# A change to a kernel

A Trainium2 kernel in raw Bass. Each change is traced through the code before it is run; then its result is given, and at the end why.

## The inputs

From the reference program:

~~~python
kernel_name = 'mk_cond_resid_d4_seqx_r4_0da226'
~~~

The reference program's inputs, by name, type and shape:

~~~text
x: float32 [2, 1024, 256]
cond_64: float32 [2, 64]
fside_16xSxS_0: float32 [16, 1024, 1024]
mask_BxS_bf1: bool [2, 1024]
mask_BxS_bk0: bool [2, 1024]
L0_cond_g_norm: float32 [256]
L0_cond_Wq: float32 [256, 1024]
L0_cond_Wkv: float32 [256, 128]
L0_cond_q_scale: float32 [64]
L0_cond_k_scale: float32 [64]
L0_cond_null_attn_bias: float32 [16]
L0_cond_w0: float32 [1, 256]
L0_cond_b0: float32 [256]
L0_cond_g0: float32 [256]
L0_cond_w1: float32 [256, 256]
L0_cond_b1: float32 [256]
L0_cond_g1: float32 [256]
L0_cond_w2: float32 [256, 16]
L0_cond_b2: float32 [16]
L0_cond_Wout: float32 [1024, 256]
L0_cond_g_out: float32 [256]
L1_cond_g_in: float32 [256]
L1_cond_null_attn_bias: float32 [16]
L1_cond_Wq: float32 [256, 1024]
L1_cond_Wkv: float32 [256, 128]
L1_cond_Wo: float32 [1024, 256]
L1_cond_g_out: float32 [256]
L2_cond_wt: float32 [8, 256]
L2_cond_wg: float32 [8, 64]
L2_cond_w_gate: float32 [8, 256, 128]
L2_cond_w_up: float32 [8, 256, 128]
L2_cond_w_down: float32 [8, 128, 256]
L2_cond_sw_gate: float32 [256, 256]
L2_cond_sw_up: float32 [256, 256]
L2_cond_sw_down: float32 [256, 256]
L3_cond_wt: float32 [8, 256]
L3_cond_wg: float32 [8, 64]
L3_cond_w_gate: float32 [8, 256, 128]
L3_cond_w_up: float32 [8, 256, 128]
L3_cond_w_down: float32 [8, 128, 256]
L3_cond_sw_gate: float32 [256, 256]
L3_cond_sw_up: float32 [256, 256]
L3_cond_sw_down: float32 [256, 256]
~~~

## The kernel

This version passes the check below. Parts that the changes do not touch are left out, as marked.

~~~python
import concourse.bass as bass
from concourse import mybir
from contextlib import ExitStack
F32 = mybir.dt.float32
F16 = mybir.dt.float16
I32 = mybir.dt.int32
U8 = mybir.dt.uint8
ALU = mybir.AluOpType
ACT = mybir.ActivationFunctionType
AX = mybir.AxisListType.X
P = 128
B, S, D = 2, 1024, 256
H, DH = 16, 64
INNER = H * DH
TILES = S // P
KC = D // P
HU = 4
# ... lines 18 to 20 left out
UW = HU * DH
E, M = 8, 128
# ... lines 23 to 27 left out
WS = 256.0
# ... lines 29 to 31 left out
TAB = S + P
# ... lines 33 to 43 left out
    def tile(self, n):
        return (n // (UNITS * HU)) % TILES
# ... lines 46 to 55 left out
def model(nc, a, out):
    plan = Plan()
    N = plan.steps
    ctx = ExitStack()
    with ctx:
# ... lines 61 to 76 left out
        v_s = [sb(f"v_s{i}", [P, B * TILES, 2, DH], F16) for i in range(2)]
        q_a = sb("q_a", [P, 2, HU * P], F16)
        q_b = sb("q_b", [P, 2, HU * P], F16)
        q_n = sb("q_n", [P, UW])
        q_sq = sb("q_sq", [P, UW])
        q_ss = sb("q_ss", [P, HU])
        q_r = sb("q_r", [P, HU])
        xt = sb("xt", [P, 2, 2, B, KC, P], F16)
        xn = sb("xn", [P, B, D])
        st6 = sb("st6", [P, B, 6])
        mv = sb("mv", [P, B, 2])
        rstd = sb("rstd", [P, B])
        k_d = sb("k_d", [P, B, 2 * DH])
        k_sq = sb("k_sq", [P, B, DH])
        k_ss = sb("k_ss", [P, B])
        k_r = sb("k_r", [P, B])
# ... lines 93 to 96 left out
        neg_null = sb("neg_null", [P, 2, HU])
# ... lines 98 to 106 left out
        ot_hi = sb("ot_hi", [P, UW], F16)
        ot_lo = sb("ot_lo", [P, UW], F16)
        y_acc = sb("y_acc", [P, B, D])
# ... lines 110 to 114 left out
        ident = sb("ident", [P, P])
        mhalf = sb("mhalf", [P, 16])
        k_scale = sb("k_scale", [P, DH])
# ... lines 118 to 124 left out
        kn_a = sb("kn_a", [P, 2], F16)
        kn_b = sb("kn_b", [P, 2], F16)
# ... lines 127 to 133 left out
        b2_sb = sb("b2_sb", [H, 1])
# ... lines 135 to 139 left out
        rh = moe_w[:, 0:2048].rearrange("p (k n) -> p k n", k=TILES)
        re = moe_w[:, 2048:4096].rearrange("p (k n) -> p k n", k=TILES)
        rht = moe_w[:, 4096:6144].rearrange("p (c k n) -> p c k n", c=KC, k=TILES)
        rvec = moe_w[:, 6144:7424].rearrange("p (v n) -> p v n", v=5)
        tab = biased[0:H, :, :].rearrange("p a n -> p (a n)")[:, 0:TAB]
# ... lines 145 to 173 left out
            at += size
        sc = [pb(f"sc{i}", [P, S]) for i in range(2)]
# ... lines 176 to 185 stand in the diff
                    x_st x_rs xn xt xt_hi xt_lo kv kv_act kv_r kv_d kv_v k_dup kt k_hi k_lo
                    d_null p_null denom r_den o_null o_raw o_n ot ot_hi ot_lo y y_acc
                    y_st y_rs y_n x_new""")
        f = sems("moe", """xt xt_hi xt_lo logit shifted exp comb gu tenth leaky h h_hi h_lo down y out""")
# ... lines 190 to 210 left out
        for i, pre in ((0, "L2_cond_"), (1, "L3_cond_")):
# ... lines 212 to 217 left out
            jobs.append(([(a[pre + "w_down"].rearrange("e m n -> m e n"), 0, (E, D))],
                         [(*ends("down"), 0, 2048)], None, 0))
            jobs.append(([(a[pre + "sw_gate"].rearrange("(k p) m -> p k m", p=P), 0, (KC, SM)),
                          (a[pre + "sw_up"].rearrange("(k p) m -> p k m", p=P), 512, (KC, SM)),
# ... lines 222 to 228 stand in the diff
            for hi, lo, at, size in ends_:
                step = min(PIECE, per) if gain is not None else PIECE
                for c in range(0, size, step):
                    w = min(step, size - c)
                    pieces.append((jn, hi[:, c:c + w], lo[:, c:c + w], at + c, w, gain,
                                   (at + c) // per if gain is not None else 0))
            job_end.append(len(pieces))
        stage_value = []
        so_far = [0, 0]
# ... lines 238 to 243 stand in the diff
            for src, at_, (c, n_) in jobs[jn][0]:
                eng.dma_start(stage[:, jn % 2, at_:at_ + c * n_].rearrange("p (c n) -> p c n", c=c),
                              src).then_inc(s_stage[jn % 2], 16)
# ... lines 247 to 262 left out
        NU = N // HU
        U0 = NU // 2
        STEP_N = UNITS * HU
# ... lines 266 to 268 left out
        def _(sp):
# ... lines 270 to 273 left out
            sp.dma_start(b2_sb[:, :], a["L0_cond_b2"].rearrange("(h a) -> h a", a=1)).then_inc(s_in["w2"], 16)
            load_job(sp, 2)
            sp.wait_ge(setup["tab"], 2)
            sp.wait_ge(setup["pad"], 1)
            for hg in range(HG):
                dst = bass.AP(table.tensor, hg * HU * P * (TAB + P), [[P * (TAB + P), HU], [TAB + P + 1, P], [1, TAB]])
                sp.dma_start(dst, tab[hg * HU:(hg + 1) * HU, :].unsqueeze(1).to_broadcast([HU, P, TAB]))\
                    .then_inc(table_in[hg], 16)
            n_jobs = 3
            for g in range(STEPS * HG):
                load_bias(sp, g)
                if n_jobs < 10 and g % 2 == 1:
                    load_job(sp, n_jobs)
                    n_jobs += 1
            for jn in range(n_jobs, len(jobs)):
                load_job(sp, jn)
            for ch in range(CHUNKS):
# ... lines 291 to 296 left out
        def _(pool):
            gp = nc.gpsimd
            chain = [0]
            def link(ins):
                chain[0] += 1
                ins.then_inc(pool_chain, 1)
                pool.wait_ge(pool_chain, chain[0])
            gp.memset(mhalf[:, :], -0.5).then_inc(setup["mhalf"], 1)
            link(gp.memset(ident[:, :], 0.0))
            gp.affine_select(out=ident[:, :], in_=ident[:, :], compare_op=ALU.not_equal, fill=1.0, base=0,
                             pattern=[[-1, P]], channel_multiplier=1).then_inc(setup["ident"], 1)
            link(gp.iota(rel_i[:, :], [[-P, TILES]], base=S - 1, channel_multiplier=-1))
            gp.tensor_copy(rel_f[:, :], rel_i[:, :]).then_inc(setup["rel"], 1)
            gp.memset(tab[:, S:TAB], NEG).then_inc(setup["pad"], 1)
            gp.memset(kn_b[:, :], 0.0).then_inc(setup["kn0"], 1)
            gp.memset(ones64[:, :], 1.0).then_inc(setup["ones"], 1)
# ... lines 313 to 322 left out
            def piece(n):
                jn, hi, lo, at_, w, gain, gc = pieces[n]
# ... lines 325 to 331 left out
                gp.tensor_tensor(lo, src, hi, ALU.subtract).then_inc(job_done, 1)
            split = [0]
# ... lines 334 to 337 left out
            def rel_rstd(r):
                pool.wait_ge(setup["stats"], r + 1)
                link(gp.tensor_scalar(r_rs[:, :], r_mv[:, :, 1], EPS, 0.0, ALU.add, ALU.add))
                gp.tensor_tensor(r_rs[:, :], r_rs[:, :], mhalf[:, 0:TILES], ALU.pow).then_inc(setup["rstd"], 1)
# ... lines 342 to 344 left out
            gp.tensor_scalar(null_r[:, :], null_r[:, :], 1e12, 1.0, ALU.min, ALU.mult).then_inc(setup["nrinv"], 1)
# ... lines 346 to 349 left out
            for n in range(FIRST, LAST):
                m, k = divmod(n, HU)
                for T in range(STEPS):
                    n0 = T * STEP_N
                    if n == n0 - 18:
                        pool.wait_ge(s["x_st"], T + 1)
# ... lines 356 to 362 stand in the diff
                    if n == n0 - 10 and T < TILES:
                        pool.wait_ge(s["kv_d"], T + 1)
                        gp.tensor_copy(k_d[:, :, DH:2 * DH], k_d[:, :, 0:DH]).then_inc(s["k_dup"], 1)
                if k == 1 and 1 <= m <= NU:
# ... lines 367 to 369 left out
                    if u >= 1:
                        pool.wait_ge(s["ot"], u)
# ... lines 372 to 384 stand in the diff
                if at_g == 0 and TILES * HG <= g < STEPS * HG:
                    t = (g // HG) % TILES
# ... lines 387 to 395 left out
                if k == 0 and 1 <= m <= NU:
# ... lines 397 to 400 left out
                    gp.tensor_tensor(denom[:, :], rows[:, u % 2, :], p_null[:, :], ALU.add).then_inc(s["denom"], 1)
# ... lines 402 to 406 left out
                for p_ in range(STEPS * B):
                    T, bt = divmod(p_, B)
                    mu = T * UNITS + (HG - 1) * B + bt
                    if n == HU * (mu + 2):
                        pool.wait_ge(s["y_st"], p_ + 1)
                        link(gp.tensor_scalar(y_rs[:, :], y_mv[:, 1:2], EPS, 0.0, ALU.add, ALU.add))
                        gp.tensor_tensor(y_rs[:, :], y_rs[:, :], mhalf[:, 0:1], ALU.pow).then_inc(s["y_rs"], 1)
                    if n == HU * (mu + 2) + 2:
                        pool.wait_ge(s["y_n"], p_ + 1)
# ... lines 416 to 422 stand in the diff
            for en in range(2 * CHUNKS * EB):
                if split[0] < len(pieces):
                    split_to(split[0] + 1)
# ... lines 426 to 429 left out
        def _(act):
            ac = nc.scalar
            for i, v in enumerate(("w0", "b0", "g0", "b1", "g1")):
                act.dma_start(rvec[:, i, :], bcast(a["L0_cond_" + v], D)).then_inc(s_in["rel"], 16)
            act.dma_start(k_scale[:, :], bcast(a["L0_cond_k_scale"], DH)).then_inc(s_in["head"], 16)
            act.dma_start(q_scale[:, :], bcast(a["L0_cond_q_scale"], DH)).then_inc(s_in["head"], 16)
            for i, pre in ((0, "L0_cond_"), (1, "L1_cond_")):
                act.dma_start(g_in[i][:, :], a[pre + ("g_norm" if i == 0 else "g_in")].rearrange("(k p) -> p k", p=P),
                              allow_slow_non_contiguous=True).then_inc(s_in["head"], 16)
                act.dma_start(g_out[i][:, :], bcast(a[pre + "g_out"], D)).then_inc(s_in["head"], 16)
                act.dma_start(null_b[i][:, :], bcast(a[pre + "null_attn_bias"], H)).then_inc(s_in["head"], 16)
# ... lines 441 to 451 left out
            act.wait_ge(setup["nt"], 1)
            ac.activation(kn_a[:, :], aux[:, 0:2 * P].rearrange("p (l n) -> p l n", l=2)[:, :, 0], ACT.Copy)\
# ... lines 454 to 466 stand in the diff
                    u = plan.unit(i)
                    act.wait_ge(s["biased"], i + 1)
                    if i >= 2:
                        act.wait_ge(s["pt"], plan.groups_done(i - 2))
                    if i % HU == 0 and u >= 2:
                        act.wait_ge(s["denom"], u - 1)
                    ac.activation(probs[:, i % 2, 0:w], biased[:, i % 2, 0:w], ACT.Exp,
                                  bias=neg_max[:, u % 2, i % HU:i % HU + 1], scale=-1.0,
                                  accum_out=rows[:, u % 2, i % HU:i % HU + 1]).then_inc(s["probs"], 1)
                if k == 3 and 0 <= m + 2 < NU:
                    u = m + 2
# ... lines 478 to 484 stand in the diff
                    if u >= 1:
                        act.wait_ge(s["o_null"], u)
                    ac.activation(p_null[:, :], d_null[:, :], ACT.Exp).then_inc(s["p_null"], 1)
                if k == 1 and 0 <= m + 2 < NU:
# ... lines 489 to 497 stand in the diff
                        layer, t = divmod(T, TILES)
                        if n == n0 - 16:
# ... lines 500 to 514 stand in the diff
                                                  scale=1.0 / WS).then_inc(s["kv_act"], 1)
                            ac.activation(v_s[layer][:, t::TILES, 0, :], kv_ps[:, :, DH:2 * DH], ACT.Copy, scale=1.0 / WS)\
                                .then_inc(s["kv_act"], 1)
# ... lines 518 to 529 stand in the diff
                        gi = now[j]
                        nb = plan.groups[gi][2]
                        act.wait_ge(s["pt"], gi + 1)
# ... lines 533 to 538 left out
            def x_hi(cn):
                for kc, bank in enumerate((op, aux)):
                    act.wait_ge(f["xt"], KC * cn + kc + 1)
                    if cn >= 2 and kc == 0:
                        act.wait_ge(f["gu"], EB * (cn - 1))
                    ac.activation(mx_hi[:, cn % 2, kc, :], bank[:, :], ACT.Copy).then_inc(f["xt_hi"], 1)
            def gate_exp(cn):
                act.wait_ge(f["shifted"], cn + 1)
                ac.activation(gl[1][:, :, :], gl[0][:, :, :], ACT.Exp).then_inc(f["exp"], 1)
# ... lines 548 to 564 left out
        def _(dve):
            ve = nc.vector
            chain = [0]
            def link(ins):
                chain[0] += 1
                ins.then_inc(dve_chain, 1)
                dve.wait_ge(dve_chain, chain[0])
# ... lines 572 to 584 left out
            ve.tensor_tensor(kn_b[0:DH, :], aux[0:DH, 0:2 * P].rearrange("p (l n) -> p l n", l=2)[:, :, 0],
                             kn_a[0:DH, :], ALU.subtract).then_inc(setup["nkb"], 1)
            dve.wait_ge(setup["mt"], 1)
# ... lines 588 to 596 left out
            last.then_inc(setup["cb"], 1)
            dve.wait_ge(setup["lg"], 1)
            ve.tensor_scalar(lg_half[:, :, :, :].rearrange("p l b e -> p (l b e)"), op[:, 64:96], 0.5, None, ALU.mult)\
                .then_inc(setup["lgh"], 1)
            dve.wait_ge(s_in["rel"], 5 * 16)
            dve.wait_ge(setup["rel"], 1)
            for k in range(TILES):
                last = ve.scalar_tensor_tensor(rh[:, k, :], rvec[:, 0, :], rel_f[:, k:k + 1], rvec[:, 1, :],
                                               ALU.mult, ALU.add)
            link(last)
            for r in range(2):
# ... lines 608 to 616 stand in the diff
                link(last)
                for k in range(TILES):
                    last = ve.bn_aggr(r_mv[:, k, :], r_st[:, k, :])
                last.then_inc(setup["stats"], 1)
                dve.wait_ge(setup["rstd"], r + 1)
                for k in range(TILES):
                    last = ve.tensor_scalar(rh[:, k, :], rh[:, k, :], r_mv[:, k, 0:1], r_rs[:, k:k + 1],
                                            ALU.subtract, ALU.mult)
# ... lines 625 to 641 stand in the diff
                    u = plan.unit(i)
                    g = i // (2 * HU)
# ... lines 644 to 646 left out
                    if i % HU == 0:
                        dve.wait_ge(s["null"], u + 1)
# ... lines 649 to 659 left out
                if k == 1 and 1 <= m <= NU:
                    u = m - 1
                    dve.wait_ge(s["denom"], u + 1)
                    ve.reciprocal(r_den[:, :], denom[:, :]).then_inc(s["r_den"], 1)
                    dve.wait_ge(s["o_null"], u + 1)
# ... lines 665 to 676 stand in the diff
                    tiles = [bt * TILES + t for bt in range(B)]
                    if n == n0 - 18:
# ... lines 679 to 686 left out
                    if n == n0 - 17:
                        dve.wait_ge(s["x_rs"], T + 1)
                        for bt in range(B):
# ... lines 690 to 711 stand in the diff
                    hg = (u % UNITS) // B
# ... lines 713 to 719 stand in the diff
                    for T in range(STEPS):
                        n0 = T * STEP_N
# ... lines 722 to 740 stand in the diff
                        dve.wait_ge(s["y"], u + 1)
                        if (u % UNITS) // B == 0:
# ... lines 743 to 753 stand in the diff
                    if j < len(now):
                        gi = now[j]
                        nb = plan.groups[gi][2]
                        dve.wait_ge(s["p_hi"], gi + 1)
                        ve.tensor_tensor(p_lo[:, gi % 4, 0:nb * P], tp[gi % 2][:, 0:nb * P],
                                         p_hi[:, gi % 4, 0:nb * P], ALU.subtract).then_inc(s["p_lo"], 1)
                    if j == 0:
                        small()
                if k == 1 and 0 <= m + 2 < U0:
                    u = m + 2
# ... lines 764 to 769 stand in the diff
                    if n == HU * (mu + 2):
                        dve.wait_ge(s["y_acc"], mu + 1)
                        link(ve.bn_stats(y_st[:, :], y_acc[:, bt, :]))
                        ve.bn_aggr(y_mv[:, :], y_st[:, :]).then_inc(s["y_st"], 1)
                    if n == HU * (mu + 2) + 1:
                        dve.wait_ge(s["y_rs"], p_ + 1)
                        ve.tensor_scalar(y_n[:, :], y_acc[:, bt, :], y_mv[:, 0:1], y_rs[:, 0:1],
                                         ALU.subtract, ALU.mult).then_inc(s["y_n"], 1)
            def x_lo(cn):
                for kc, bank in enumerate((op, aux)):
                    dve.wait_ge(f["xt_hi"], KC * cn + kc + 1)
                    ve.tensor_tensor(mx_lo[:, cn % 2, kc, :], bank[:, :], mx_hi[:, cn % 2, kc, :], ALU.subtract)\
                        .then_inc(f["xt_lo"], 1)
            def over_e(t_):
                return t_[:, :].unsqueeze(2).to_broadcast([P, CHUNK, E])
            def gate_shift(cn):
# ... lines 786 to 792 left out
                ve.tensor_tensor(gl[0][:, :, :], gl[2][:, :, :], over_e(gm[0]), ALU.subtract).then_inc(f["shifted"], 1)
# ... lines 794 to 854 left out
        def _(pe):
            te = nc.tensor
            def three(out_, l_hi, l_lo, r_hi, r_lo, first, last):
                te.matmul(out_, l_hi, r_hi, start=first, stop=False)
                te.matmul(out_, l_hi, r_lo, start=False, stop=False)
                return te.matmul(out_, l_lo, r_hi, start=False, stop=last)
# ... lines 861 to 867 left out
            for l in range(2):
                for kc in range(KC):
                    at_ = (l * KC + kc) * E
# ... lines 871 to 874 left out
            for l in range(2):
                for b in range(B):
                    at_ = 64 + (l * B + b) * E
                    last = te.matmul(op[:, at_:at_ + E], cond_b[:, b, :], wg_t[:, l, :], start=True, stop=True)
            last.then_inc(setup["lg"], 1)
            for r in range(2):
                pe.wait_ge(setup["h"], r + 1)
                for kc in range(KC):
                    for k in range(TILES):
                        last = te.transpose(sc[kc][:, k * P:(k + 1) * P], rh[:, k, kc * P:(kc + 1) * P], ident[:, :])
                    last.then_inc(setup["pt"], 1)
                pe.wait_ge(setup["t"], KC * (r + 1))
                if r == 0:
# ... lines 888 to 892 left out
                    last.then_inc(setup["mm"], 1)
                else:
                    pe.wait_ge(s_in["w2"], 2 * 16)
                    for i in range(2):
                        for kc in range(KC):
                            last = te.matmul(tp[i][0:H, :], w2_sb[:, kc, :],
# ... lines 899 to 909 stand in the diff
                bt = plan.unit(n) % B
                nk = plan.tile(n) + 1
                u = plan.unit(n)
                if gi == plan.first_group[n] and h == 0 and u >= 1:
                    pe.wait_ge(s["o_raw"], u)
                if gi == plan.first_group[n] and plan.unit(n) % UNITS == 0 and h == 0:
                    pe.wait_ge(s["kv_v"], plan.unit(n) // UNITS + 1)
                pe.wait_ge(s["p_lo"], gi + 1)
                o_h = op[:, h * DH:(h + 1) * DH]
                for jj in range(nb):
                    j = j0 + jj
                    v_hi = v_s[layer][:, bt * TILES + j, 0, :]
                    v_lo = v_s[layer][:, bt * TILES + j, 1, :]
                    cols = slice(jj * P, (jj + 1) * P)
                    last = three(o_h, p_hi[:, gi % 4, cols], p_lo[:, gi % 4, cols], v_hi, v_lo,
                                 j == 0, j == nk - 1)
# ... lines 926 to 931 stand in the diff
                    bt, h = u % B, i % HU
                    if i == 0:
                        pe.wait_ge(setup["penalty"], 2)
                        pe.wait_ge(setup["mm"], 3)
                    if h == 0:
                        pe.wait_ge(s["q_dup"], u + 1)
                        pe.wait_ge(s["q_lo"], u + 1)
                        if u % UNITS == 0:
                            pe.wait_ge(s["k_lo"], u // UNITS + 1)
                    if i >= 2:
# ... lines 942 to 947 stand in the diff
                        te.matmul(o_, q_a[:, u % 2, cols], k_a[layer][:, bt, c0:c0 + cw], start=True, stop=False)
                        last = te.matmul(o_, q_b[:, u % 2, cols], k_b[layer][:, bt, c0:c0 + cw],
                                         start=False, stop=True)
# ... lines 951 to 987 stand in the diff
                def small():
                    for T in range(STEPS):
# ... lines 990 to 1038 stand in the diff
                now, before = plan.at(n), plan.at(n - 1)
                for j in range(max(1, len(now), len(before))):
                    if j < len(now):
# ... lines 1042 to 1049 left out
                        last.then_inc(s["pt"], 1)
# ... lines 1051 to 1053 left out
                        small()
            def x_t(cn):
# ... lines 1056 to 1063 stand in the diff
                        if kc == 1:
                            pe.wait_ge(f["shifted"], cn)
# ... lines 1066 to 1070 left out
                    last.then_inc(f["xt"], 1)
            def logits(cn):
                layer = cn // CHUNKS
                pe.wait_ge(f["xt_lo"], KC * (cn + 1))
                for i_ in range(CHUNK):
                    cols = slice(i_ * P, (i_ + 1) * P)
# ... lines 1077 to 1098 left out
            def down(en):
# ... lines 1100 to 1107 left out
                for i_ in range(CHUNK):
                    if i_ % 2 == 0 and en >= 1:
                        pe.wait_ge(f["y"], CHUNK * (en - 1) + i_ + 2)
                    cols = slice(i_ * P, (i_ + 1) * P)
# ... lines 1112 to 1134 left out
    for name, value in inputs.items():
# ... lines 1136 to 1143 left out
~~~

## The check

Each version is built for the chip and then run in the instruction-level simulator with its race detector on. The run must end, and the outputs must be finite and agree with the reference within bounds. A version can fail by a data race, a semaphore race, a deadlock, NaN or inf, wrong values, a read of memory that it has not written, or a refusal by the build. The simulator fills memory that was never written with NaN and refuses most reads of bytes that still belong to an earlier tile.

## Change 1, to the kernel above

~~~diff
--- before.py
+++ after.py
@@ -176,10 +176,16 @@
         tp = [pb(f"tp{i}", [P, 512]) for i in range(2)]
         op = pb("op", [P, 512])
         aux = pb("aux", [P, 512])
+        def free_banks(n):
+            return n < N - 4 and all(plan.tile(max(i, 0)) < TILES // 2 for i in range(n + 1, n + 4))
+        def banks(n):
+            if free_banks(n):
+                return aux, sc[n // 2 % 2][:, 512:1024]
+            return aux, aux
         def sems(part, names):
             return {name: sem(part + "_" + name) for name in names.split()}
         setup = sems("setup", """mhalf ident rel kn0 place ones penalty big pad nss nrinv nkd nt nka nkb
-                    mt mtd cb lg lgh stats rstd z exp h pt t mm tab""")
+                    mt mtd cb lg lgh stats rstd z tanh h pt t mm tab""")
         s = sems("attn", """scores bias biased probs
                     pt p_hi p_lo pv
                     q_proj q_sq q_ss q_r q_nd q_na q_t q_hi q_lo q_dup q_null null
@@ -222,7 +228,7 @@
                           (a[pre + "sw_down"].rearrange("(k p) m -> p k m", p=P), 1024, (SM // P, D))],
                          [(*ends("sgate"), 0, 512), (*ends("sup"), 512, 512),
                           (*ends("sdown"), 1024, 512)], None, 0))
-        PIECE = 512
+        PIECE = 256
         pieces = []
         job_end = []
         for jn, (_, ends_, gain, per) in enumerate(jobs):
@@ -238,6 +244,8 @@
         for jn, (loads, *_rest) in enumerate(jobs):
             so_far[jn % 2] += 16 * len(loads)
             stage_value.append(so_far[jn % 2])
+        def kv_acts(T):
+            return 5 * min(T + 1, TILES) + 3 * max(0, T + 1 - TILES)
         def load_job(eng, jn):
             if jn >= 2:
                 eng.wait_ge(job_done, job_end[jn - 2])
@@ -356,7 +364,7 @@
                         link(gp.tensor_scalar(rstd[:, :], mv[:, :, 1], EPS, 0.0, ALU.add, ALU.add))
                         gp.tensor_tensor(rstd[:, :], rstd[:, :], mhalf[:, 0:B], ALU.pow).then_inc(s["x_rs"], 1)
                     if n == n0 - 12 and T < TILES:
-                        pool.wait_ge(s["kv_act"], 3 * (T + 1))
+                        pool.wait_ge(s["kv_act"], kv_acts(T))
                         link(gp.tensor_tensor(k_r[:, :], k_ss[:, :], mhalf[:, 0:B], ALU.pow))
                         gp.tensor_scalar(k_r[:, :], k_r[:, :], 1e12 / WS, 1.0, ALU.min, ALU.mult)\
                             .then_inc(s["kv_r"], 1)
@@ -372,13 +380,11 @@
                     gp.tensor_tensor(o_n[:, :, :], o_raw[:, :, :],
                                      r_den[:, :].unsqueeze(2).to_broadcast([P, HU, DH]), ALU.mult)\
                         .then_inc(s["o_n"], 1)
-                if k == 3 and 0 <= m + 2 < NU:
-                    u = m + 2
-                    pool.wait_ge(s["q_hi"], u + 1)
-                    gp.tensor_copy(q_a[0:DH, u % 2, :], q_b[0:DH, u % 2, :]).then_inc(s["q_dup"], 1)
                 if k == 1 and 0 <= m + 2 < U0:
                     u = m + 2
                     pool.wait_ge(s["q_ss"], u + 1)
+                    if u >= 1:
+                        pool.wait_ge(s["q_nd"], u)
                     link(gp.tensor_tensor(q_r[:, :], q_ss[:, :], mhalf[:, 0:HU], ALU.pow))
                     gp.tensor_scalar(q_r[:, :], q_r[:, :], 1e12 / WS, 1.0, ALU.min, ALU.mult).then_inc(s["q_r"], 1)
                 g, at_g = divmod(n + 8, 2 * HU)
@@ -416,7 +422,7 @@
                         link(gp.tensor_tensor(y_g[:, :], y_n[:, :], g_out[T // TILES][:, :], ALU.mult))
                         x_t = x[:, bt * TILES + T % TILES, :]
                         gp.tensor_tensor(x_t, x_t, y_g[:, :], ALU.add).then_inc(s["x_new"], 1)
-                if k == 1 and split[0] < job_end[9] and n >= 2 * HU * (2 * (pieces[split[0]][0] - 3) + 1):
+                if k == 2 and split[0] < job_end[9] and n >= 2 * HU * (2 * (pieces[split[0]][0] - 3) + 1):
                     split_to(split[0] + 1)
             split_to(job_end[9])
             pool.wait_ge(s["biased"], N)
@@ -454,13 +460,14 @@
                 .then_inc(setup["nka"], 1)
             for r in range(2):
                 act.wait_ge(setup["z"], r + 1)
-                ac.activation(re, rh, ACT.Exp, scale=-1.0).then_inc(setup["exp"], 1)
+                ac.activation(re, rh, ACT.Tanh, scale=0.5).then_inc(setup["tanh"], 1)
                 for kc in range(KC):
                     act.wait_ge(setup["pt"], KC * r + kc + 1)
                     ac.activation(rht[:, kc, :, :].rearrange("p k n -> p (k n)"), sc[kc][:, :], ACT.Copy)\
                         .then_inc(setup["t"], 1)
             for n in range(FIRST, LAST):
                 m, k = divmod(n, HU)
+                first, second = banks(n)
                 i = n + 1
                 if 0 <= i < N:
                     w = P * (plan.tile(i) + 1)
@@ -478,7 +485,9 @@
                     act.wait_ge(s["q_t"], u + 1)
                     if u >= 2:
                         act.wait_ge(s["scores"], HU * (u - 1))
-                    ac.activation(q_b[0:DH, u % 2, :], aux[0:DH, :], ACT.Copy).then_inc(s["q_hi"], 1)
+                    ac.activation(q_b[0:DH, u % 2, :], first[0:DH, :], ACT.Copy).then_inc(s["q_hi"], 1)
+                    act.wait_ge(s["q_hi"], u + 1)
+                    ac.activation(q_a[0:DH, u % 2, :], q_b[0:DH, u % 2, :], ACT.Copy).then_inc(s["q_dup"], 1)
                 if k == 0 and 1 <= m <= NU:
                     u = m - 1
                     act.wait_ge(s["d_null"], u + 1)
@@ -489,9 +498,11 @@
                     u = m + 2
                     act.wait_ge(s["q_proj"], u + 1)
                     if u < U0:
-                        ac.activation(q_sq[:, :], aux[:, 0:UW], ACT.Square).then_inc(s["q_sq"], 1)
-                    else:
-                        ac.activation(q_n[:, :], aux[:, 0:UW], ACT.Copy, scale=DH ** -0.5 / WS).then_inc(s["q_na"], 1)
+                        if u >= 1:
+                            act.wait_ge(s["q_ss"], u)
+                        ac.activation(q_sq[:, :], first[:, 0:UW], ACT.Square).then_inc(s["q_sq"], 1)
+                    ac.activation(q_n[:, :], first[:, 0:UW], ACT.Copy, scale=1.0 if u < U0 else DH ** -0.5 / WS)\
+                        .then_inc(s["q_na"], 1)
                 def small():
                     for T in range(STEPS):
                         n0 = T * STEP_N
@@ -500,15 +511,18 @@
                             act.wait_ge(s["xt"], T + 1)
                             if T >= 2:
                                 act.wait_ge(s["q_proj"], UNITS * (T - 1))
-                            ac.activation(xt[:, T % 2, 0, :, :, :].rearrange("p b c n -> p (b c n)"), aux[:, :], ACT.Copy)\
+                            ac.activation(xt[:, T % 2, 0, :, :, :].rearrange("p b c n -> p (b c n)"), second[:, :], ACT.Copy)\
                                 .then_inc(s["xt_hi"], 1)
                         if n == n0 - 12:
                             act.wait_ge(s["kv"], T + 1)
-                            kv_ps = aux[:, 0:B * 2 * DH].rearrange("p (b n) -> p b n", b=B)
+                            if T >= 1:
+                                act.wait_ge(s["kt"], T)
+                            kv_ps = second[:, 0:B * 2 * DH].rearrange("p (b n) -> p b n", b=B)
                             if layer == 0:
                                 for bt in range(B):
                                     ac.activation(k_sq[:, bt, :], kv_ps[:, bt, 0:DH], ACT.Square,
                                                   accum_out=k_ss[:, bt:bt + 1]).then_inc(s["kv_act"], 1)
+                                ac.activation(k_d[:, bt, 0:DH], kv_ps[:, bt, 0:DH], ACT.Copy).then_inc(s["kv_act"], 1)
                             else:
                                 for i_ in range(2):
                                     ac.activation(k_d[:, :, i_ * DH:(i_ + 1) * DH], kv_ps[:, :, 0:DH], ACT.Copy,
@@ -518,12 +532,12 @@
                         if n == n0 - 8:
                             act.wait_ge(s["kt"], T + 1)
                             ac.activation(k_a[layer][:, :, t * P:(t + 1) * P],
-                                          aux[:, 0:B * P].rearrange("p (b n) -> p b n", b=B), ACT.Copy)\
+                                          second[:, 0:B * P].rearrange("p (b n) -> p b n", b=B), ACT.Copy)\
                                 .then_inc(s["k_hi"], 1)
                     if k == 2 and 0 <= m - 1 < NU:
                         u = m - 1
                         act.wait_ge(s["ot"], u + 1)
-                        ac.activation(ot_hi[:, :], aux[:, 0:UW], ACT.Copy).then_inc(s["ot_hi"], 1)
+                        ac.activation(ot_hi[:, :], second[:, 0:UW], ACT.Copy).then_inc(s["ot_hi"], 1)
                 now = plan.at(n)
                 for j in range(max(1, len(now))):
                     if j < len(now):
@@ -608,9 +622,10 @@
                 if r == 1:
                     dve.wait_ge(setup["mm"], 1)
                     for i in range(2):
-                        last = ve.tensor_tensor(rh[:, 4 * i:4 * i + 4, :],
-                                                sc[i][:, :].rearrange("p (k n) -> p k n", k=4),
-                                                rvec[:, 3, :].unsqueeze(1).to_broadcast([P, 4, D]), ALU.add)
+                        last = ve.scalar_tensor_tensor(rh[:, 4 * i:4 * i + 4, :],
+                                                       sc[i][:, :].rearrange("p (k n) -> p k n", k=4), 0.5,
+                                                       rvec[:, 3, :].unsqueeze(1).to_broadcast([P, 4, D]),
+                                                       ALU.mult, ALU.add)
                     link(last)
                 for k in range(TILES):
                     last = ve.bn_stats(r_st[:, k, :], rh[:, k, :])
@@ -625,17 +640,16 @@
                 link(last)
                 ve.tensor_tensor(rh, rh, rvec[:, 2 + 2 * r, :].unsqueeze(1).to_broadcast([P, TILES, D]), ALU.mult)\
                     .then_inc(setup["z"], 1)
-                dve.wait_ge(setup["exp"], r + 1)
-                link(ve.tensor_scalar(re, re, 1.0, None, ALU.add))
-                link(ve.reciprocal(re, re))
-                ve.tensor_tensor(rh, rh, re, ALU.mult).then_inc(setup["h"], 1)
+                dve.wait_ge(setup["tanh"], r + 1)
+                ve.scalar_tensor_tensor(rh, re, 1.0, rh, ALU.add, ALU.mult).then_inc(setup["h"], 1)
             for i in range(2):
                 dve.wait_ge(setup["mm"], 2 + i)
-                ve.tensor_scalar(tab[:, i * 512:(i + 1) * 512], tp[i][0:H, :], b2_sb[:, 0:1], None, ALU.add)\
+                ve.tensor_scalar(tab[:, i * 512:(i + 1) * 512], tp[i][0:H, :], 0.5, b2_sb[:, 0:1], ALU.mult, ALU.add)\
                     .then_inc(setup["tab"], 1)
             dve.wait_ge(s_in["x"], 16)
             for n in range(FIRST, LAST):
                 m, k = divmod(n, HU)
+                first, second = banks(n)
                 i = n + 2
                 if 0 <= i < N:
                     w = P * (plan.tile(i) + 1)
@@ -665,12 +679,6 @@
                     dve.wait_ge(s["pv"], plan.groups_done(n - 2))
                     ve.tensor_tensor(o_raw[:, :, :], op[:, 0:UW].rearrange("p (h d) -> p h d", h=HU),
                                      o_null[:, :, :], ALU.add).then_inc(s["o_raw"], 1)
-                if k == 2 and 0 <= m + 2 < U0:
-                    u = m + 2
-                    dve.wait_ge(s["q_r"], u + 1)
-                    ve.tensor_tensor(q_n[:, :].rearrange("p (h d) -> p h d", h=HU),
-                                     aux[:, 0:UW].rearrange("p (h d) -> p h d", h=HU),
-                                     q_r[:, :].unsqueeze(2).to_broadcast([P, HU, DH]), ALU.mult).then_inc(s["q_nd"], 1)
                 for T in range(STEPS):
                     n0 = T * STEP_N
                     layer, t = divmod(T, TILES)
@@ -690,22 +698,16 @@
                             last = ve.tensor_scalar(xn[:, bt, :], x[:, tiles[bt], :], mv[:, bt, 0:1],
                                                     rstd[:, bt:bt + 1], ALU.subtract, ALU.mult)
                         last.then_inc(s["xn"], 1)
-                    if n == n0 - 11:
-                        kv_ps = aux[:, 0:B * 2 * DH].rearrange("p (b n) -> p b n", b=B)
-                        dve.wait_ge(s["kv_act"], 3 * (T + 1))
-                        if layer == 0:
-                            dve.wait_ge(s["kv_r"], T + 1)
-                            for bt in range(B):
-                                last = ve.scalar_tensor_tensor(k_d[:, bt, 0:DH], kv_ps[:, bt, 0:DH],
-                                                               k_r[:, bt:bt + 1], k_scale[:, :], ALU.mult, ALU.mult)
-                            last.then_inc(s["kv_d"], 1)
-                        ve.scalar_tensor_tensor(v_s[layer][:, t::TILES, 1, :], kv_ps[:, :, DH:2 * DH], 1.0 / WS,
-                                                v_s[layer][:, t::TILES, 0, :], ALU.mult, ALU.subtract)\
-                            .then_inc(s["kv_v"], 1)
+                    if n == n0 - 11 and layer == 0:
+                        dve.wait_ge(s["kv_r"], T + 1)
+                        for bt in range(B):
+                            last = ve.scalar_tensor_tensor(k_d[:, bt, 0:DH], k_d[:, bt, 0:DH],
+                                                           k_r[:, bt:bt + 1], k_scale[:, :], ALU.mult, ALU.mult)
+                        last.then_inc(s["kv_d"], 1)
                 if k == 3 and 0 <= m + 2 < NU:
                     u = m + 2
                     dve.wait_ge(s["q_hi"], u + 1)
-                    ve.tensor_tensor(q_a[DH:P, u % 2, :], aux[0:DH, :], q_b[0:DH, u % 2, :], ALU.subtract)\
+                    ve.tensor_tensor(q_a[DH:P, u % 2, :], first[0:DH, :], q_b[0:DH, u % 2, :], ALU.subtract)\
                         .then_inc(s["q_lo"], 1)
                 if k == 0 and 0 <= m + 1 < NU:
                     u = m + 1
@@ -713,7 +715,7 @@
                     dve.wait_ge(s["q_null"], u + 1)
                     if u >= 2:
                         dve.wait_ge(s["d_null"], u - 1)
-                    ve.scalar_tensor_tensor(neg_null[:, u % 2, :], aux[:, 0:HU], -1.0,
+                    ve.scalar_tensor_tensor(neg_null[:, u % 2, :], first[:, 0:HU], -1.0,
                                             null_b[u // U0][:, hg * HU:(hg + 1) * HU], ALU.mult, ALU.subtract)\
                         .then_inc(s["null"], 1)
                 def small():
@@ -722,19 +724,25 @@
                         layer, t = divmod(T, TILES)
                         if n == n0 - 16:
                             dve.wait_ge(s["xt_hi"], T + 1)
-                            ve.tensor_tensor(xt[:, T % 2, 1, :, :, :].rearrange("p b c n -> p (b c n)"), aux[:, :],
+                            ve.tensor_tensor(xt[:, T % 2, 1, :, :, :].rearrange("p b c n -> p (b c n)"), second[:, :],
                                              xt[:, T % 2, 0, :, :, :].rearrange("p b c n -> p (b c n)"), ALU.subtract)\
                                 .then_inc(s["xt_lo"], 1)
+                        if n == n0 - 12:
+                            dve.wait_ge(s["kv_act"], kv_acts(T))
+                            kv_ps = second[:, 0:B * 2 * DH].rearrange("p (b n) -> p b n", b=B)
+                            ve.scalar_tensor_tensor(v_s[layer][:, t::TILES, 1, :], kv_ps[:, :, DH:2 * DH], 1.0 / WS,
+                                                    v_s[layer][:, t::TILES, 0, :], ALU.mult, ALU.subtract)\
+                                .then_inc(s["kv_v"], 1)
                         if n == n0 - 8:
                             dve.wait_ge(s["k_hi"], T + 1)
                             cols = slice(t * P, (t + 1) * P)
                             ve.tensor_tensor(k_b[layer][0:DH, :, cols],
-                                             aux[0:DH, 0:B * P].rearrange("p (b n) -> p b n", b=B),
+                                             second[0:DH, 0:B * P].rearrange("p (b n) -> p b n", b=B),
                                              k_a[layer][0:DH, :, cols], ALU.subtract).then_inc(s["k_lo"], 1)
                     if k == 2 and 0 <= m - 1 < NU:
                         u = m - 1
                         dve.wait_ge(s["ot_hi"], u + 1)
-                        ve.tensor_tensor(ot_lo[:, :], aux[:, 0:UW], ot_hi[:, :], ALU.subtract).then_inc(s["ot_lo"], 1)
+                        ve.tensor_tensor(ot_lo[:, :], second[:, 0:UW], ot_hi[:, :], ALU.subtract).then_inc(s["ot_lo"], 1)
                     if k == 3 and 0 <= m - 1 < NU:
                         u = m - 1
                         bt = u % B
@@ -743,11 +751,11 @@
                             T = u // UNITS
                             if T >= 1:
                                 dve.wait_ge(s["y_n"], B * (T - 1) + bt + 1)
-                            ve.tensor_scalar(y_acc[:, bt, :], aux[:, 0:D], 1.0 / WS, None, ALU.mult)\
+                            ve.tensor_scalar(y_acc[:, bt, :], second[:, 0:D], 1.0 / WS, None, ALU.mult)\
                                 .then_inc(s["y_acc"], 1)
                         else:
                             dve.wait_ge(s["y_acc"], u - 1)
-                            ve.scalar_tensor_tensor(y_acc[:, bt, :], aux[:, 0:D], 1.0 / WS, y_acc[:, bt, :],
+                            ve.scalar_tensor_tensor(y_acc[:, bt, :], second[:, 0:D], 1.0 / WS, y_acc[:, bt, :],
                                                     ALU.mult, ALU.add).then_inc(s["y_acc"], 1)
                 now = plan.at(n)
                 for j in range(max(1, len(now))):
@@ -764,6 +772,13 @@
                     dve.wait_ge(s["q_sq"], u + 1)
                     ve.reduce_sum(q_ss[:, :], q_sq[:, :].rearrange("p (h d) -> p h d", h=HU), AX)\
                         .then_inc(s["q_ss"], 1)
+                if k == 2 and 0 <= m + 2 < U0:
+                    u = m + 2
+                    dve.wait_ge(s["q_r"], u + 1)
+                    dve.wait_ge(s["q_na"], u + 1)
+                    q_h = q_n[:, :].rearrange("p (h d) -> p h d", h=HU)
+                    ve.tensor_tensor(q_h, q_h, q_r[:, :].unsqueeze(2).to_broadcast([P, HU, DH]), ALU.mult)\
+                        .then_inc(s["q_nd"], 1)
                 for p_ in range(STEPS * B):
                     T, bt = divmod(p_, B)
                     mu = T * UNITS + (HG - 1) * B + bt
@@ -899,11 +914,14 @@
                                              rht[:, kc, 4 * i:4 * i + 4, :].rearrange("p k n -> p (k n)"),
                                              start=(kc == 0), stop=(kc == KC - 1))
                         last.then_inc(setup["mm"], 1)
-            free = [(setup["nkb"], 1)]
-            def take_aux(*after):
-                for sem_, value in free:
+            free = {0: [], 1: [], 2: [(setup["nkb"], 1)]}
+            def release(b_):
+                for sem_, value in free[b_]:
                     pe.wait_ge(sem_, value)
-                free[:] = after
+            def take(second_, *after):
+                b_ = slot_n // 2 % 2 if second_ and free_banks(slot_n) else 2
+                release(b_)
+                free[b_] = after
             def pv(gi):
                 n, j0, nb = plan.groups[gi]
                 layer, h = plan.layer(n), n % HU
@@ -926,6 +944,8 @@
                 last.then_inc(s["pv"], 1)
             for n in range(FIRST, LAST):
                 m, k = divmod(n, HU)
+                slot_n = n
+                first, second = banks(n)
                 i = n + 3
                 if 0 <= i < N:
                     layer, t, u = plan.layer(i), plan.tile(i), plan.unit(i)
@@ -942,6 +962,9 @@
                         pe.wait_ge(s["biased"], i - 1)
                     cols = slice(h * P, (h + 1) * P)
                     w = P * (t + 1)
+                    if w > 512:
+                        release(i % 2)
+                        free[i % 2] = ()
                     for c0 in range(0, w, 512):
                         cw = min(512, w - c0)
                         o_ = sc[i % 2][:, c0:c0 + cw]
@@ -951,37 +974,38 @@
                     last.then_inc(s["scores"], 1)
                 if k == 3 and 0 <= m + 2 < NU:
                     u = m + 2
-                    take_aux((s["q_lo"], u + 1))
-                    if u >= U0:
-                        pe.wait_ge(s["q_na"], u - U0 + 1)
+                    take(False, (s["q_lo"], u + 1))
+                    pe.wait_ge(s["q_na"], u + 1)
+                    if u < U0:
+                        pe.wait_ge(s["q_nd"], u + 1)
                     for h in range(HU):
-                        last = te.transpose(aux[0:DH, h * P:(h + 1) * P], q_n[:, h * DH:(h + 1) * DH], ident[:, :])
+                        last = te.transpose(first[0:DH, h * P:(h + 1) * P], q_n[:, h * DH:(h + 1) * DH], ident[:, :])
                     last.then_inc(s["q_t"], 1)
                 if k == 0 and 0 <= m + 1 < NU:
                     u = m + 1
                     layer = u // U0
-                    take_aux((s["null"], u + 1))
+                    take(False, (s["null"], u + 1))
                     pe.wait_ge(s["q_dup"], u + 1)
                     if u == 0:
                         pe.wait_ge(setup["big"], 1)
                     for h in range(HU):
                         cols = slice(h * P, (h + 1) * P)
-                        te.matmul(aux[:, h:h + 1], q_a[:, u % 2, cols], kn_a[:, layer:layer + 1], start=True, stop=False)
-                        last = te.matmul(aux[:, h:h + 1], q_b[:, u % 2, cols], kn_b[:, layer:layer + 1],
+                        te.matmul(first[:, h:h + 1], q_a[:, u % 2, cols], kn_a[:, layer:layer + 1], start=True, stop=False)
+                        last = te.matmul(first[:, h:h + 1], q_b[:, u % 2, cols], kn_b[:, layer:layer + 1],
                                          start=False, stop=True)
                     last.then_inc(s["q_null"], 1)
                 if k == 1 and 0 <= m + 2 < NU:
                     u = m + 2
                     layer = u // U0
                     T, hg, bt = u // UNITS, (u % UNITS) // B, u % B
-                    take_aux((s["q_nd"], u + 1) if u < U0 else (s["q_na"], u - U0 + 1))
+                    take(False, (s["q_na"], u + 1), (s["q_sq"], min(u + 1, U0)))
                     if hg == 0:
                         pe.wait_ge(s["xt_lo"], T + 1)
                         if T % TILES == 0:
                             pe.wait_ge(job_done, job_end[3 * layer])
                     for kc in range(KC):
                         cols = slice(hg * UW, (hg + 1) * UW)
-                        last = three(aux[:, 0:UW], xt[:, T % 2, 0, bt, kc, :], xt[:, T % 2, 1, bt, kc, :],
+                        last = three(first[:, 0:UW], xt[:, T % 2, 0, bt, kc, :], xt[:, T % 2, 1, bt, kc, :],
                                      wq[layer][:, 0, kc, cols], wq[layer][:, 1, kc, cols],
                                      kc == 0, kc == KC - 1)
                     last.then_inc(s["q_proj"], 1)
@@ -990,49 +1014,49 @@
                         n0 = T * STEP_N
                         layer, t = divmod(T, TILES)
                         if n == n0 - 16:
-                            take_aux((s["xt_lo"], T + 1))
+                            take(True, (s["xt_lo"], T + 1))
                             pe.wait_ge(s["xn"], T + 1)
                             for bt in range(B):
                                 for kc in range(KC):
                                     at_ = (bt * KC + kc) * P
-                                    last = te.transpose(aux[:, at_:at_ + P], xn[:, bt, kc * P:(kc + 1) * P], ident[:, :])
+                                    last = te.transpose(second[:, at_:at_ + P], xn[:, bt, kc * P:(kc + 1) * P], ident[:, :])
                             last.then_inc(s["xt"], 1)
                         if n == n0 - 12:
-                            take_aux((s["kv_v"], T + 1))
+                            take(True, (s["kv_v"], T + 1))
                             pe.wait_ge(s["xt_lo"], T + 1)
                             if t == 0:
                                 pe.wait_ge(job_done, job_end[3 * layer + 1])
                             for bt in range(B):
                                 for kc in range(KC):
-                                    last = three(aux[:, bt * 2 * DH:(bt + 1) * 2 * DH],
+                                    last = three(second[:, bt * 2 * DH:(bt + 1) * 2 * DH],
                                                  xt[:, T % 2, 0, bt, kc, :], xt[:, T % 2, 1, bt, kc, :],
                                                  wkv[layer][:, 0, kc, :], wkv[layer][:, 1, kc, :],
                                                  kc == 0, kc == KC - 1)
                             last.then_inc(s["kv"], 1)
                         if n == n0 - 8:
-                            take_aux((s["k_lo"], T + 1))
+                            take(True, (s["k_lo"], T + 1))
                             if layer == 0:
                                 pe.wait_ge(s["k_dup"], T + 1)
                             for bt in range(B):
-                                last = te.transpose(aux[:, bt * P:(bt + 1) * P], k_d[:, bt, :], ident[:, :])
+                                last = te.transpose(second[:, bt * P:(bt + 1) * P], k_d[:, bt, :], ident[:, :])
                             last.then_inc(s["kt"], 1)
                     if k == 2 and 0 <= m - 1 < NU:
                         u = m - 1
-                        take_aux((s["ot_lo"], u + 1))
+                        take(True, (s["ot_lo"], u + 1))
                         pe.wait_ge(s["o_n"], u + 1)
                         o_f = o_n[:, :, :].rearrange("p h d -> p (h d)")
                         for cc in range(UW // P):
-                            last = te.transpose(aux[:, cc * P:(cc + 1) * P], o_f[:, cc * P:(cc + 1) * P], ident[:, :])
+                            last = te.transpose(second[:, cc * P:(cc + 1) * P], o_f[:, cc * P:(cc + 1) * P], ident[:, :])
                         last.then_inc(s["ot"], 1)
                     if k == 3 and 0 <= m - 1 < NU:
                         u = m - 1
                         layer, hg = u // U0, (u % UNITS) // B
-                        take_aux((s["y_acc"], u + 1))
+                        take(True, (s["y_acc"], u + 1))
                         if u % U0 == 0:
                             pe.wait_ge(job_done, job_end[3 * layer + 2])
                         for cc in range(UW // P):
                             rows_ = hg * (UW // P) + cc
-                            last = three(aux[:, 0:D], ot_hi[:, cc * P:(cc + 1) * P], ot_lo[:, cc * P:(cc + 1) * P],
+                            last = three(second[:, 0:D], ot_hi[:, cc * P:(cc + 1) * P], ot_lo[:, cc * P:(cc + 1) * P],
                                          wo[layer][:, 0, rows_, :], wo[layer][:, 1, rows_, :],
                                          cc == 0, cc == UW // P - 1)
                         last.then_inc(s["y"], 1)
@@ -1056,8 +1080,7 @@
                 ch = cn % CHUNKS
                 for kc, bank in enumerate((op, aux)):
                     if cn == 0:
-                        for sem_, value in free:
-                            pe.wait_ge(sem_, value)
+                        release(2)
                         pe.wait_ge(s["x_new"], STEPS * B)
                     else:
                         pe.wait_ge(f["xt_lo"], KC * (cn - 1) + kc + 1)
~~~

### Trace

**Step 1. Hunks in order.**
- Adds `free_banks(n)` and `banks(n)`: a second PSUM target, `sc[n // 2 % 2][:, 512:1024]`, beside `aux`. Semaphore `setup["exp"]` is renamed `tanh`.
- `PIECE` 512 to 256: width of the weight-splitting pieces, and thus `pieces`, `job_end`.
- Adds `kv_acts(T)`: expected value of `s["kv_act"]`.
- Pool: the kv wait becomes `kv_acts(T)`; the `q_dup` copy is removed; a wait on `q_nd` is added before `q_r`; the split moves to `k == 2`.
- ACT: Tanh with scale 0.5; `q_hi` reads `first`; a new `q_a` copy increments `q_dup`; `q_sq` waits `q_ss`, and `q_n` is always copied; xt, kv, kt and ot read `second`; a `kt` wait and a `k_d` copy are added.
- DVE setup: 0.5 factors, a fused `(re + 1) * rh`.
- DVE loop: `q_nd` moves to the end and works in place on `q_n`; `kv_d` works in place on `k_d`; `kv_v` moves into `small()` at `n0 - 12`; reads go through `first`/`second`.
- PE: `free` becomes three lists, with `release` and `take`; scores wider than 512 release a bank; targets become `first`/`second`; `x_t` releases slot 2.

**Step 2. Setup algebra.** Is the gate still SiLU? `re = tanh(z/2)`, then `(re + 1) * rh` is z(1 + tanh(z/2)) = 2·silu(z). For r = 1, `sc * 0.5 + rvec[:, 3]` takes the factor out before the bias; for the table, `tp * 0.5 + b2_sb` does the same. The DVE write of `rh` waits `setup["tanh"] >= r + 1`, which the ACT instruction reading `rh` increments. Both `scalar_tensor_tensor` inputs are SBUF tensors starting at partition 0. The algebra balances.

**Step 3. Pieces.** `job_end` is computed from `len(pieces)`, so its waits follow the new `PIECE`. The body of `split_to` is left out. The printed loops show no fixed piece count.

**Step 4. First bank use.** HG, UNITS and FIRST are defined in lines left out; the slots at n = -16 and n = -12 do not depend on UNITS for T = 0. At n = -16, `plan.tile(max(i, 0))` is the tile of step 0, so `free_banks` is true. `-16 // 2 % 2` = 0, and `second` is `sc[0][:, 512:1024]`. `take` computes the same slot 0 with an empty `free[0]`. Could setup still be using the bank? The r = 1 transposes wrote `sc[0]`; ACT read it and incremented `t`; PE passed `pe.wait_ge(setup["t"], KC * (r + 1))`, which is 4. That wait closes the question. Afterwards `free[0] = ((xt_lo, 1),)`.

**Step 5. kv at n = -12, T = 0.** `-12 // 2 % 2` = 0, again `sc[0]`. PE waits `xt_lo >= 1`, issues the matmuls and increments `kv` to 1. ACT waits `kv >= 1`; with T = 0 it skips the new `kt` wait. Does ACT produce the number of increments that `kv_acts` promises? `kv_acts(0) = 5 * min(1, 8) + 3 * max(0, 1 - 8)` = 5. The ACT code for layer 0 is:
- `for bt in range(B):` with the Square and `.then_inc(s["kv_act"], 1)`: B = 2, so 2 increments.
- `ac.activation(k_d[:, bt, 0:DH], kv_ps[:, bt, 0:DH], ACT.Copy).then_inc(s["kv_act"], 1)`: it stands at the column of `for`, not at the column of the Square. It is outside the loop and runs once, with `bt` left at 1: 1 increment.
- `ac.activation(v_s[layer][:, t::TILES, 0, :], ...)`, after the if/else: 1 increment.

The total is 4, not 5. Layer 1 has two `k_d` copies through `i_` plus the v copy, 3, which agrees with the formula's second term. The 5 would need two `k_d` copies.

**Step 6. Who waits on it.** DVE in `small()` at n = -12 runs `dve.wait_ge(s["kv_act"], kv_acts(T))`, which is `>= 5`. Pool at n = -12 waits for the same 5. The value stands at 4.

**Step 7. Can a later increment supply the fifth?** The only other printed `kv_act` increments belong to T = 1, at n = STEP_N - 12, and ACT must get there. At n = -8 ACT executes `act.wait_ge(s["kt"], T + 1)`, needing `kt >= 1`. PE at n = -8 has slot `-8 // 2 % 2` = 0, whose `free[0]` is now `(kv_v, 1)`. `kv_v` is incremented only by the DVE instruction behind the blocked wait. PE also needs `k_dup >= 1`; Pool's `k_dup` copy waits `kv_d`, DVE's `kv_d` waits `kv_r`, and Pool's `kv_r` stands behind its own wait for 5. So ACT waits for PE, PE for DVE and Pool, and those for ACT's fifth increment. The cycle is closed. STEP_N is at least HU = 4 times the units per step, so T = 1 comes at n >= -8; were it as small as -8, ACT in `small()` would still visit T = 0's `n0 - 8` block first.

**Step 8. Is the missing copy met as an unwritten read first?** `k_d[:, 0, 0:DH]` is never written by ACT in layer 0, and the in-place DVE multiply at `n0 - 11` would read it. That DVE instruction comes after the blocked n = -12 wait on the same queue and also waits `kv_r >= 1`. It is never issued.

**Step 9. Moved q path.** The ACT `q_a` copy reads `q_b` after `act.wait_ge(s["q_hi"], u + 1)`, so the same-engine read-after-write is covered. The removed Pool copy took its `q_hi` wait with it, and this replaces it. The in-place `q_n` multiply waits both `q_r` and `q_na`, and PE's transpose waits `q_nd`. Re-writing `q_n` for the next unit is ordered through `q_proj`, whose `take` inherits `(q_lo, ...)` and `(null, ...)`, both downstream of `q_t`. Neither `q_sq` nor `q_r` runs unguarded: ACT waits `q_ss >= u`, and Pool's next `q_r` waits `q_nd`. These are first reached at n = -7, after the stall.

**Step 10. Scores and the shared bank.** For `w > 512`, `release(i % 2)` precedes the matmuls and then `free[i % 2] = ()`. The bank is given to small work only where tiles n + 1 to n + 3 are below 4, so narrow scores use columns 0 to 511 only, a different 2 KiB bank. No scores matmul comes earlier than n = -12.

**Step 11. Weighing.** The certain fault is the count: 4 increments against a wait for 5 on two engines, at the first kv step, on every schedule. The unwritten half of `k_d` lies behind that wait and should not be met. The forecast is a deadlock near n = -12, with DVE and Pool waiting on `kv_act`, and PE and ACT soon stopped at n = -8.

Verdict before the run: it deadlocks (chance of passing: 2 in 100).

### Result

The version deadlocked.

~~~text
DeadlockException: Deadlock detected!
simulate(): machine quiescent with 20 timeline(s) still parked — deadlock:
  core 0 I-17889: parked on SemWait { wait: SyncWait { sync_type: semaphore, id: 159, ant_name: Some("attn_kv_v"), wait_mode: sem_ge_imm, wait_value: Some(1), wait_reg: None }, receive_overhead_ns: 12 }
  core 0 I-3276: parked on SemWait { wait: SyncWait { sync_type: semaphore, id: 161, ant_name: Some("attn_kt"), wait_mode: sem_ge_imm, wait_value: Some(1), wait_reg: None }, receive_overhead_ns: 8 }
  core 0 I-385: parked on SemWait { wait: SyncWait { sync_type: semaphore, id: 156, ant_name: Some("attn_kv_act"), wait_mode: sem_ge_imm, wait_value: Some(5), wait_reg: None }, receive_overhead_ns: 35 }
[cut]
~~~

## Trying a fix

Step 5 found this fault: ACT's `k_d` copy stands outside `for bt in range(B)`, giving 2 + 1 + 1 = 4 increments. The message shows `attn_kv_act` waiting for 5, `attn_kt` for 1 and `attn_kv_v` for 1, the cycle of step 7. Lowering the count would leave batch 0 unwritten, so the copy belongs in the loop.

~~~diff
--- before.py
+++ after.py
@@ -523,5 +523,5 @@
                                     ac.activation(k_sq[:, bt, :], kv_ps[:, bt, 0:DH], ACT.Square,
                                                   accum_out=k_ss[:, bt:bt + 1]).then_inc(s["kv_act"], 1)
-                                ac.activation(k_d[:, bt, 0:DH], kv_ps[:, bt, 0:DH], ACT.Copy).then_inc(s["kv_act"], 1)
+                                    ac.activation(k_d[:, bt, 0:DH], kv_ps[:, bt, 0:DH], ACT.Copy).then_inc(s["kv_act"], 1)
                             else:
                                 for i_ in range(2):
~~~

Each layer 0 step now gives 2 Squares, 2 copies and 1 v copy, the 5 that `kv_acts` counts, and layer 1 still gives 3. Both halves of `k_d` are written before DVE's in-place multiply, and the `kt` wait guards their reuse. The stall hid everything after n = -12, so a fault in the shared `sc` banks or the moved q path could still show. Their printed waits appear complete, which makes a pass likely. Chance of passing: 88 in 100.

The patched version deadlocked.

~~~text
DeadlockException: Deadlock detected!
simulate(): machine quiescent with 23 timeline(s) still parked — deadlock:
  core 0 I-10688: parked on SemWait { wait: SyncWait { sync_type: semaphore, id: 203, ant_name: Some("bias_in0"), wait_mode: sem_ge_imm, wait_value: Some(96), wait_reg: None }, receive_overhead_ns: 7 }
  core 0 I-10689: parked on DeviceAcquire { device: Engine { engine: DVE, component: WAIT_STAGE }, role: OTHER, parts: DeviceParts { mask: 65535, mode: 0 } }
  core 0 I-10690: parked on DeviceAcquire { device: Engine { engine: DVE, component: WAIT_STAGE }, role: OTHER, parts: DeviceParts { mask: 65535, mode: 0 } }
  core 0 I-10692: parked on DeviceAcquire { device: Engine { engine: DVE, component: WAIT_STAGE }, role: OTHER, parts: DeviceParts { mask: 65535, mode: 0 } }
[cut]
~~~

### A second try, on top of the first

The first fault is gone: the run passes the kv step and meets a fault it hid. DVE waits for `bias_in0` at 96. At a likely 16 per load, that is the sixth even group, `g` = 10, needed by DVE at n = 78. SP first runs `load_job(sp, 7)` after `g` = 9, waiting for `job_end[5]`. `PIECE = 256` likely turns the four 512-wide pieces of jobs 3 and 5 into eight, while Pool still splits one per four slots. Job 3 ends at n = 38, job 4's two pieces at 46, job 5 at 78. Pool's slot 78 is `n0 - 18` for T = 3 and waits for `x_st` before that split, behind DVE's bias wait. The cycle closes. Doubled pieces need doubled turns; splitting at even `k` keeps `PIECE`.

~~~diff
--- before.py
+++ after.py
@@ -423,5 +423,5 @@
                         x_t = x[:, bt * TILES + T % TILES, :]
                         gp.tensor_tensor(x_t, x_t, y_g[:, :], ALU.add).then_inc(s["x_new"], 1)
-                if k == 2 and split[0] < job_end[9] and n >= 2 * HU * (2 * (pieces[split[0]][0] - 3) + 1):
+                if k % 2 == 0 and split[0] < job_end[9] and n >= 2 * HU * (2 * (pieces[split[0]][0] - 3) + 1):
                     split_to(split[0] + 1)
             split_to(job_end[9])
~~~

Eight pieces now fit in the 16 slots between job starts: job 3 ends at n = 22, job 4 at 26 and job 5 at 54, well before the bias load for slot 78. Later jobs keep that pace. The first piece of job 3 moves to n = 8, still behind its gate, and its stage load needs only the early bias loads. The remaining risk is a fault later in the loop, in the shared banks, which neither run has reached. Chance of passing: 85 in 100.

The patched version passed the check.

The run confirms that both deadlocks are gone, with `PIECE = 256` and the copies kept; the patched version was not run on a chip. It cures both faults and adds no wait, but gives up the change's single splitting slot per unit. The second try guessed at left-out lines: 16 per bias load, the jobs' piece counts, the units per step and the place of DVE's bias wait. No run tested the other hunks alone.

## Why change 1 failed

Two rules decide the case. Where each `then_inc` adds 1, a `wait_ge` needs as many executed increments as it names. Before the change each layer 0 step gave 2 Squares and 1 `v_s` copy, and both waits asked for 3.

The second is about pace. SP issues in order, so a `load_job` that waits for `job_done` also holds back every later bias load. Pool must finish the pieces of job `jn - 2` before DVE needs the next bias group, because Pool itself waits for DVE in the same loop. Narrower pieces mean more splits for each wide job; where the loop has no turns to spare, as here, the splits per unit can rise or the jobs can be loaded further apart. Before the change, wider pieces at one split per unit kept up.

A chip would hang too, since the semaphores are the kernel's own and the Trainium skill's page on debugging hangs lists unsatisfiable semaphore waits as a cause. The chip case is not run.

The trace in hindsight. The forecast was right. Step 5 decided it by the count, and steps 6 and 7 closed the cycle. Step 3 looked for a fixed piece count and did not ask whether one split per unit keeps pace with twice the pieces; the second deadlock lay there. Step 8's unwritten `k_d[:, 0, 0:DH]` lay behind the first stall, and the first patch writes it. Steps 9 and 10 concern later work, whose printed lines the patched version keeps and which its passing run covered.

To carry over. When a change replaces a wait's constant by a computed count, count the increments actually executed per trip, reading each `then_inc` at its own indentation, and compare the total with the formula for each layer. When it cuts work into smaller pieces, check also that the loop gives enough turns before an in-order queue waits for the last piece.
